# A change to a kernel

A Trainium2 kernel in raw Bass. Each change is traced through the code before it is run; then its result is given, and at the end why.

## The inputs

From the reference program:

~~~python
kernel_name = 'mk_gnn_resnorm_d1_gnn_r16_6e1e0a'
~~~

The reference program's inputs, by name, type and shape:

~~~text
x: float32 [3125, 128]
src: int32 [103125]
dst: int32 [103125]
L0_gnn_Wq1: float32 [128, 512]
L0_gnn_bq1: float32 [512]
L0_gnn_Wk1: float32 [128, 512]
L0_gnn_bk1: float32 [512]
L0_gnn_Wv1: float32 [128, 512]
L0_gnn_bv1: float32 [512]
L0_gnn_Ws1: float32 [128, 512]
L0_gnn_bs1: float32 [512]
L0_gnn_Wq2: float32 [512, 256]
L0_gnn_bq2: float32 [256]
L0_gnn_Wk2: float32 [512, 256]
L0_gnn_bk2: float32 [256]
L0_gnn_Wv2: float32 [512, 256]
L0_gnn_bv2: float32 [256]
L0_gnn_Ws2: float32 [512, 128]
L0_gnn_bs2: float32 [128]
~~~

## The kernel

This version passes the check below. Parts that the changes do not touch are left out, as marked.

~~~python
import math
from contextlib import ExitStack
import concourse.bass as bass
import concourse.mybir as mybir
F32 = mybir.dt.float32
F16 = mybir.dt.float16
BF16 = mybir.dt.bfloat16
I32 = mybir.dt.int32
ALU = mybir.AluOpType
ACT = mybir.ActivationFunctionType
AX = mybir.AxisListType
N = 3125
TP = 125
NT = N // TP
C = 128
H1, H2 = 4, 2
E = 103125
CE = 125
NCH = E // CE
CG = 11
CP = NCH // CG
PT = 4
PW = PT * TP
PIECES = [(a, min(a + PW, N)) for a in range(0, N, PW)]
NP = len(PIECES)
# ... lines 26 to 32 left out
EXP_PARTS = ((0, 1), (2, 3), (4, 5, 6))
LEAD = 5
NORM_GROUPS = ((0, 12), (12, 23), (23, NT))
STORES_AT = {(14, 0): ((0, 6),), (14, 1): ((6, 12),), (24, 1): ((12, 18),), (NT, 0): ((18, 23), (23, NT))}
# ... lines 37 to 60 stand in the diff
STEEP = 2.0 ** 100
NO_COUNT = 2.0 ** -60
SCALE = float(C) ** -0.5
TINY = 1e-30
# ... lines 65 to 72 left out
def wait(eng, sem, value):
    if not (isinstance(value, int) and value <= 0):
        eng.wait_ge(sem, value)
def blocks_in(cut):
    return range(cut[0] // C, -(-cut[1] // C))
def width_of(b):
    return min(C, N - b * C)
def build(nc, x, src, dst, Wq1, bq1, Wk1, bk1, Wv1, bv1, Ws1, bs1,
# ... lines 81 to 83 left out
    with ExitStack() as ctx:
        def sb(name, shape, dt=F32):
            return ctx.enter_context(nc.sbuf_tensor(name, shape, dt))
        ident = sb("ident", [C, C])
        s_seen = ctx.enter_context(nc.semaphore("wait_seen"))
        h_max = sb("h_max", [C, H1, NT, 1])
# ... lines 90 to 98 stand in the diff
                "Ws": sb1("Ws1_sb", [C, 1, H1 * C]),
                "bq": sb1("bq1_sb", [C, H1]),
                "bs": sb1("bs1_sb", [TP, H1 * C]),
            }
# ... lines 103 to 105 left out
        with ExitStack() as lay:
            def sb2(name, shape, dt=F32):
                return lay.enter_context(nc.sbuf_tensor(name, shape, dt))
# ... lines 109 to 117 left out
            xres = sb2("xres", [TP, NT, C])
# ... lines 119 to 121 left out
class Scales:
    def __init__(self, nc, sb, sem, layer, H, KC, W, v_row, bias_cols, v_back, abs_w, up, bank, ident):
        self.nc, self.H, self.KC, self.W = nc, H, KC, W
        self.v_row, self.cols = v_row, bias_cols
        self.v_back, self.abs_w, self.bank, self.ident = v_back, abs_w, bank, ident
# ... lines 127 to 129 left out
        self.up = up
        names = ("abs_weights", "feature_bounds", "bounds_summed", "ratio", "root", "scales", "scale_columns", "scaled")
        (self.s_abs, self.s_top, self.s_bound, self.s_ratio, self.s_root, self.s_up, self.s_colp, self.s_scaled) = (
            sem(f"{n}_ready{layer}") for n in names)
    def magnitudes(self, act):
        for i in range(3):
            act.activation(self.abs_w[:, i, :, :], self.W[i][:, :, :], ACT.Abs).then_inc(self.s_abs, 1)
            act.activation(self.abs_rows[:, i, :], self.v_row[:, :] if i == 2 else self.abs_rows[:, i, :], ACT.Abs).then_inc(self.s_abs, 1)
    def root(self, act):
        act.wait_ge(self.s_ratio, 1)
        act.activation(self.up[:, 0, :], self.up[:, 0, :], ACT.Sqrt).then_inc(self.s_root, 1)
    def bounds(self, pe):
        pe.wait_ge(self.s_abs, 6)
        pe.wait_ge(self.s_top, 1)
        for i in range(3):
# ... lines 145 to 147 left out
            last.then_inc(self.s_bound, 1)
# ... lines 149 to 162 left out
    def inverse(self, dve, link, to, of, sem=None):
        link(dve.tensor_scalar(to.bitcast(I32), of.bitcast(I32), -1, INVERSE, ALU.mult, ALU.add), sem)
# ... lines 165 to 168 left out
    def scale_bounds(self, dve, link):
        up, bound, H = self.up, self.abs_rows, self.H
        for i in range(3):
            dve.wait_ge(self.s_bound, i + 1)
            ins = dve.scalar_tensor_tensor(bound[:, i, :], self.bank[i][:, 0:H * C], TINY, bound[:, i, :], ALU.max, ALU.add)
# ... lines 174 to 176 left out
        dve.tensor_tensor(up[:, 0, :], bound[:, 1, :], up[:, 0, :], ALU.mult).then_inc(self.s_ratio, 1)
# ... lines 178 to 181 left out
    def scale_weights(self, dve, link):
        up, H = self.up, self.H
# ... lines 184 to 186 left out
        for i in (0, 2, 1):
            w = self.W[i]
            factor = up[:, i, :].unsqueeze(1).broadcast_to([C, self.KC, H * C])
            dve.tensor_tensor(w[:, :, :], w[:, :, :], factor, ALU.mult).then_inc(self.s_scaled, 1)
        dve.tensor_tensor(self.v_row[:, :], self.v_row[:, :], up[:, 2, :], ALU.mult).then_inc(self.s_scaled, 1)
    def scale_columns(self, dve, link):
        H = self.H
        dve.wait_ge(self.s_colp, 1)
        for i in range(2):
            b = self.cols[i]
            dve.tensor_tensor(b[:, :], b[:, :], self.bank[4][:, i * H:(i + 1) * H], ALU.mult).then_inc(self.s_scaled, 1)
# ... lines 198 to 203 stand in the diff
                         ident, L, mask_dram):
    xT, KT, V = L["featT"], L["KT"], L["V"]
    with ExitStack() as ctx:
        def sb(name, shape, dt=F32):
            return ctx.enter_context(nc.sbuf_tensor(name, shape, dt))
        def sem(name):
            return ctx.enter_context(nc.semaphore(name))
# ... lines 211 to 225 stand in the diff
        ones, ones_f = sb("ones", [CP, 1], BF16), sb("ones_f", [C, 1])
        window_dst = sb("window_dst", [C, WG])
        chunk_f, skip = sb("chunk_f", [C, WG]), sb("skip_in_chunk", [C, WG])
        chunk_i, start_i = sb("chunk_i", [C, WG], I32), sb("start_i", [C, WG], I32)
        inside, many = sb("inside", [C, 1]), sb("many", [1, 1], I32)
        def late(t0, n, dt):
            return V[:, t0:t0 + n, :, :, :].rearrange("p t h a c -> p (t h a c)").bitcast(dt)
# ... lines 233 to 250 stand in the diff
        slow_cols = [hot_flat[:, i * SH + WB * ROWS:(i + 1) * SH] for i in range(2 * SLOW)]
        banks = ctx.enter_context(nc.psum_tensor("mask_banks", [C, 8, 512], F32))
        bank = [banks[:, i, :] for i in range(8)]
        s_last = sem("chunk_ends_loaded")
        s_x, s_wk, s_bias, s_late = (sem(n) for n in ("x_loaded", "weights_loaded", "bias_loaded", "late_loaded"))
        s_ident0, s_ident, s_minus, s_const = (sem(n) for n in ("ident_zeroed", "ident_ready", "minus_ready", "const_ready"))
# ... lines 257 to 259 left out
        s_probe = [sem(f"probe{n}_loaded") for n in range(WG)]
        s_start = sem("start_ready")
        s_got = [[sem(f"window_{end}{n}_loaded") for n in range(WG)] for end in ("dst", "src")]
        s_list, s_lp = sem("edge_values_ready"), sem("edge_values_in_psum")
        s_rel = [sem("row_values_ready"), sem("column_values_ready")]
        s_in, s_inp, s_many = sem("inside_ready"), sem("inside_in_psum"), sem("many_ready")
# ... lines 266 to 271 stand in the diff
        s_ends, s_ends_list, s_ep, s_e = (sem(n) for n in ("edge_lists_loaded", "edge_lists_converted", "ends_in_psum", "ends_ready"))
        s_ghot, s_gfree, s_gcnt, s_glog, s_gstored = (sem(n) for n in (
# ... lines 274 to 287 stand in the diff
            return rel[:, kind, n * C * KW:(n + 1) * C * KW, :].rearrange("e (w k) two -> e w k two", k=KW)
        def psum_values(kind):
# ... lines 290 to 312 stand in the diff
            @block.sync
            def _(sp):
                with nc.allow_non_contiguous_dma("the last destination of each chunk"):
                    sp.dma_start(last_i[:, :], dst.rearrange("(p g e) -> p g e", p=CP, g=CG)[:, :, CE - 1:CE]
                                 .rearrange("p g one -> p (g one)")).then_inc(s_last, 16)
                for r0, r1 in ROW_SPLIT:
                    sp.dma_start(xres[r0:r1, :, :], x.rearrange("(t p) c -> p t c", p=TP)[r0:r1, :, :]).then_inc(s_x, 16)
# ... lines 320 to 331 stand in the diff
                act.dma_start(L["Wq"][:, 0, :], Wq).then_inc(s_wk, 16)
                act.dma_start(Wv_sb[:, 0, :], Wv).then_inc(s_wk, 16)
                for i, b in enumerate((bk, bq)):
                    act.dma_start(scales.abs_rows[:, i, :], b.partition_broadcast(C)).then_inc(s_rows, 16)
                act.dma_start(bv_sb[:, :], bv.partition_broadcast(C)).then_inc(s_rows, 16)
                with nc.allow_non_contiguous_dma("small bias columns"):
                    act.dma_start(bk_sb[:, :], bk.rearrange("(h c) -> c h", c=C)).then_inc(s_bias, 16)
                    act.dma_start(L["bq"][:, :], bq.rearrange("(h c) -> c h", c=C)).then_inc(s_bias, 16)
                act.dma_start(L["bs"][:, :], bs.partition_broadcast(TP)).then_inc(s_late, 16)
                act.dma_start(L["Ws"][:, 0, :], Ws).then_inc(s_late, 16)
                def column_values(n):
                    act.wait_ge(s_lp, n + 1)
# ... lines 344 to 359 stand in the diff
                    ins.then_inc((s_hi, s_lo)[part], 1)
                column_values(0)
                for n, g in enumerate(x_groups):
                    act.wait_ge(s_xtp, n + 1)
                    act.copy(xT[:, 0, g[0] * TP:(g[-1] + 1) * TP],
                             bank[EB[n % 2]][:, 0:len(g) * TP]).then_inc(s_xt, 1)
# ... lines 366 to 368 left out
                act.wait_ge(s_const, 5)
                for b in range(NBAT):
                    if b in LISTS_AT:
                        column_values(LISTS_AT.index(b) + 1)
                    if b == ROOT_AT:
                        scales.root(act)
# ... lines 375 to 391 stand in the diff
                    def general_store(b, u):
                        act.wait_ge(s_gcnt, b + 1)
# ... lines 394 to 403 stand in the diff
                            general_store(PAIRS * i + (u + 1), (u + 1) % PAIRS)
            @block.gpsimd
            def _(pool):
                pool.iota(first_dst[:, :], [[WD, NWP]], base=-int(MID), channel_multiplier=0,
                          allow_small_or_imprecise_dtypes=True).then_inc(s_const, 1)
                pool.memset(ones[:, :], 1.0).then_inc(s_const, 1)
                pool.iota(window_dst[:, :], [[WD * C, WG]], base=0, channel_multiplier=WD,
                          allow_small_or_imprecise_dtypes=True).then_inc(s_const, 1)
                pool.memset(ident[:, :], 0.0).then_inc(s_ident0, 1)
                pool.wait_ge(s_ident0, 1)
                pool.affine_select(out=ident[:, :], in_=ident[:, :], compare_op=ALU.not_equal, fill=1.0, base=0,
# ... lines 415 to 425 stand in the diff
                                            bass.IndirectOffsetOnAxis(ap=chunk_i[:, n:n + 1], axis=0)).then_inc(s_probe[n], 16)
                for n in range(WG):
                    pool.wait_ge(s_start, 1 if n == 0 else 2)
                    for which, ends in enumerate((dst, src)):
                        pool.indirect_dma_start(got[which][:, n * SLOTS:(n + 1) * SLOTS], None,
                                                ends.rearrange("(e one) -> e one", one=1),
                                                bass.IndirectOffsetOnAxis(ap=start_i[:, n:n + 1], axis=0)
# ... lines 433 to 442 stand in the diff
                def link(ins, sem=None):
                    chain[0] += sem is None
                    ins.then_inc(sem or s_dve, 1)
                    dve.wait_ge(sem or s_dve, chain[0] if sem is None else 1)
                dve.memset(zeros[:, :], 0.0).then_inc(s_log, PAIRS)
# ... lines 448 to 450 left out
                dve.wait_ge(s_const, 3)
# ... lines 452 to 456 left out
                def first_slots(g0, g1):
# ... lines 458 to 465 left out
                    link(dve.scalar_tensor_tensor(skip[:, g0:g1], chunk_f[:, g0:g1], float(CE), skip[:, g0:g1], ALU.mult, ALU.add))
                    dve.tensor_scalar(start_i[:, g0:g1], skip[:, g0:g1], float(E - SLOTS), None, ALU.min).then_inc(s_start, 1)
                def slot_values(g0, g1):
                    for n in range(g0, g1):
                        for which in range(2):
# ... lines 471 to 477 stand in the diff
                    dve.scalar_tensor_tensor(col_v[:, a:b], digit[:, a:b], -float(CB), got[1][:, a:b], ALU.mult, ALU.add).then_inc(s_list, 1)
# ... lines 479 to 504 stand in the diff
                    if b == LISTS_AFTER:
                        slot_values(1, WG)
                    if b - 1 in LISTS_AT:
                        row_values(LISTS_AT.index(b - 1) + 1)
                    if b == SCALE_AFTER:
                        dve.wait_ge(s_bias, 32)
# ... lines 511 to 523 stand in the diff
                def ends_on_partitions(which):
                    for n, (of, g0, g1) in enumerate(e_groups):
                        if of == which:
                            dve.wait_ge(s_ep, n + 1)
                            to = (row_of, col_of)[which].rearrange("e (p g) -> e g p", g=CG)[:, g0:g1, :]
                            dve.tensor_copy(to, bank[EB[n % 2]][0:CE, 0:(g1 - g0) * CP].rearrange("e (g p) -> e g p", p=CP)
                                            ).then_inc(s_e, 1)
                dve.wait_ge(s_many, 1)
                is_many = dve.value_load(many[0:1, 0:1], min_val=0, max_val=1)
                with dve.If(is_many > 0):
# ... lines 534 to 543 stand in the diff
                    dve.wait_ge(s_e, len(e_groups))
# ... lines 545 to 551 stand in the diff
                        ins.then_inc(s_ghot, 1)
                    with dve.Fori(0, NBAT) as b:
                        general_hots(b, 0, 0)
                        with dve.Fori(0, NCH // SLOW // 2) as c:
                            for u in range(2):
                                dve.wait_ge(s_gfree, b * (NCH // SLOW) + (2 * c + u + 1))
                                general_hots(b, 2 * c + u + 1, 1 - u)
                        dve.wait_ge(s_gfree, b * (NCH // SLOW) + NCH // SLOW)
            @block.tensor
            def _(pe):
                pe.wait_ge(s_const, 3)
                pe.wait_ge(s_below, CG)
# ... lines 564 to 568 left out
                def list_transposes(n):
                    pe.wait_ge(s_list, 2 if n == 0 else 4)
                    for i in range(2):
                        wait(pe, s_rel[i], n)
                    if n > 0:
                        pe.wait_ge(scales.s_ratio, 1)
                    for i, values in enumerate((row_v, col_v)):
                        for k in range(KW):
                            ins = pe.transpose(bank[LIST_BANKS[i]][:, k * C:(k + 1) * C],
                                               values[:, n * SLOTS + k * C:n * SLOTS + (k + 1) * C], ident[:, :])
                    ins.then_inc(s_lp, 1)
# ... lines 580 to 601 stand in the diff
                list_transposes(0)
                pe.wait_ge(s_x, 16 * len(ROW_SPLIT))
                for n, g in enumerate(x_groups):
                    wait(pe, s_xt, n - 1)
                    for t in g:
                        last_mm = pe.transpose(bank[EB[n % 2]][:, (t - g[0]) * TP:(t - g[0] + 1) * TP],
                                               xres[:, t, :], ident[0:TP, 0:TP])
                    last_mm.then_inc(s_xtp, 1)
                for b in range(NBAT):
                    u = b % PAIRS
# ... lines 612 to 624 stand in the diff
                        scales.columns(pe)
                    if b == CHECK_AFTER + 1:
                        pe.wait_ge(s_in, 1)
                        pe.wait_ge(s_const, 4)
# ... lines 629 to 646 stand in the diff
                        for g in range(g0, g1):
                            last_mm = pe.transpose(bank[EB[n % 2]][0:CE, (g - g0) * CP:(g - g0 + 1) * CP],
                                                   ends_f[:, which, g * CE:(g + 1) * CE], ident[0:CP, 0:CP])
                        last_mm.then_inc(s_ep, 1)
                    pe.wait_ge(s_e, len(e_groups))
# ... lines 652 to 664 stand in the diff
                            for half in range(2):
                                chunks(2 * c + half, half)
                        chunks(CS - 1, 0)
                        for j in range(BANKS_PER):
                            ins = pe.matmul(counts(u)[:, j, 0:1], zeros[:, 0:ROWS], zeros[:, 0:1], start=False, stop=True,
                                            skip_group_check=True)
                        ins.then_inc(s_gcnt, 1)
# ... lines 672 to 676 left out
def projections2(nc, x, bs2, xres, Wk, bk, Wv, bv, Wq, bq, Ws, L, hT_dram, h_max, ident):
    hT, KT, V = L["featT"], L["KT"], L["V"]
    with ExitStack() as ctx:
        def sb(name, shape, dt=F32):
            return ctx.enter_context(nc.sbuf_tensor(name, shape, dt))
        def sem(name):
            return ctx.enter_context(nc.semaphore(name))
        Wk_sb, Wv_sb = sb("Wk2_sb", [C, H1, H2 * C]), sb("Wv2_sb", [C, H1, H2 * C])
        bk_sb, bv_sb = sb("bk2_sb", [C, H2]), sb("bv2_sb", [C, H2 * C])
        up = sb("scale_up2", [C, 3, H2 * C])
        abs_w = sb("abs_w2", [C, 3, H1, H2 * C])
        k_now, v_now = sb("k_now2", [C, 2, JW]), sb("v_now2", [C, 2, H2, C])
        bank = [ctx.enter_context(nc.psum_tensor(f"proj_bank{i}", [C, 512], F32)) for i in range(5)]
        s_h = [sem(f"h_loaded{p}") for p in range(NP)]
# ... lines 691 to 697 left out
        scales = Scales(nc, sb, sem, 2, H2, H1, (Wk_sb, L["Wq"], Wv_sb), bv_sb,
                        (bk_sb, L["bq"]), L["v_back"], abs_w, up, bank, ident)
        with nc.Block() as block:
            @block.sync
            def _(sp):
                sp.dma_start(Wk_sb[:, :, :], Wk.rearrange("(k c) n -> c k n", c=C)).then_inc(s_w, 16)
                sp.dma_start(L["Wq"][:, :, :], Wq.rearrange("(k c) n -> c k n", c=C)).then_inc(s_w, 16)
                sp.dma_start(Wv_sb[:, :, :], Wv.rearrange("(k c) n -> c k n", c=C)).then_inc(s_w, 16)
                for i, b in enumerate((bk, bq)):
                    sp.dma_start(scales.abs_rows[:, i, :], b.partition_broadcast(C)).then_inc(s_rows, 16)
                sp.dma_start(bv_sb[:, :], bv.partition_broadcast(C)).then_inc(s_rows, 16)
                for p, (a, b) in enumerate(JPIECES):
                    sp.dma_start(hT[:, :, a:b], hT_dram[:, :, a:b]).then_inc(s_h[p], 16)
                for r0, r1 in ROW_SPLIT:
                    sp.dma_start(xres[r0:r1, :, :], x.rearrange("(t p) c -> p t c", p=TP)[r0:r1, :, :]).then_inc(s_x, 16)
                sp.dma_start(bs_sb[:, :], bs2.partition_broadcast(TP)).then_inc(s_x, 16)
            @block.scalar
            def _(act):
                with nc.allow_non_contiguous_dma("small bias columns"):
                    act.dma_start(bk_sb[:, :], bk.rearrange("(h c) -> c h", c=C)).then_inc(s_bias, 16)
                    act.dma_start(L["bq"][:, :], bq.rearrange("(h c) -> c h", c=C)).then_inc(s_bias, 16)
                act.dma_start(L["Ws"][:, :, :], Ws.rearrange("(k c) n -> c k n", c=C)).then_inc(s_late, 16)
# ... lines 720 to 723 left out
                scales.wait_scaled(act)
                for n in range(H2 * NP):
                    h, (a, b) = n % H2, JPIECES[n // H2]
                    act.wait_ge(s_kp, n + 1)
                    wait(act, s_klo, n - 1)
                    for to in (k_now[:, n % 2, 0:b - a], KT[:, h, 0, a:b]):
                        act.activation(to, bank[n % 2][:, 0:b - a], ACT.Identity, bias=bk_sb[:, h:h + 1]).then_inc(s_k, 1)
# ... lines 731 to 742 left out
            def _(dve):
                chain = [0]
                def link(ins, sem=None):
                    chain[0] += sem is None
                    ins.then_inc(sem or s_dve, 1)
                    dve.wait_ge(sem or s_dve, chain[0] if sem is None else 1)
# ... lines 749 to 795 left out
def attention(nc, layer, H, KC, L, mask_dram, ident, s_seen, done=(), hT_dram=None, h_max=None, xres=None, y=None, stats=None, out=None):
    featT, KT, V, v_back, Wq, Ws, bq = (L[n] for n in ("featT", "KT", "V", "v_back", "Wq", "Ws", "bq"))
    W = H * C if layer == 1 else C
    with ExitStack() as ctx:
        def sb(name, shape, dt=F32):
            return ctx.enter_context(nc.sbuf_tensor(f"{name}_l{layer}", shape, dt))
        def bank(name):
            return ctx.enter_context(nc.psum_tensor(f"{name}_l{layer}", [C, 512], F32))
        def sem(name):
            return ctx.enter_context(nc.semaphore(f"{name}_l{layer}"))
# ... lines 806 to 815 left out
        rows = sb("rows", [TP, W])
# ... lines 817 to 824 left out
        S = [bank(f"score{i}") for i in range(3)]
# ... lines 826 to 841 left out
        if layer == 1:
            s_rp, s_r, s_stored, s_top = (sem(n) for n in ("rowsT_in_psum", "rowsT_ready", "rowsT_stored", "largest_taken"))
# ... lines 844 to 867 left out
        def score_bank_back(h, p):
            banks = [(q + g) % 3 for g in range(2) for q in range(NP)]
# ... lines 870 to 879 left out
        with nc.Block() as block:
# ... lines 881 to 941 left out
            def _(pool):
# ... lines 943 to 947 left out
                def low_parts(s, h):
                    for p in range(ND):
                        a, b = CUTS[p]
                        half = half_of(p)
# ... lines 952 to 1066 left out
            def _(dve):
# ... lines 1068 to 1141 left out
                def tile(t, i, parity):
                    for h in range(H):
                        s = t * H + h
                        for k in range(NP):
# ... lines 1146 to 1168 left out
                            if k == 0 and h == 1:
                                dve.wait_ge(s_sp, t + 1)
                                wait(dve, s_out, t * H)
                                add = L["bs"][:, :] if layer == 1 else xres[:, bass.ds(t, 1), :].rearrange("p a c -> p (a c)")
# ... lines 1173 to 1200 left out
            def _(pe):
# ... lines 1202 to 1243 left out
                def values(s, h, q):
# ... lines 1245 to 1251 left out
                def flipped_values(s, h, p):
                    half = half_of(p)
# ... lines 1254 to 1311 left out
~~~

## The check

Each version is built for the chip and then run in the instruction-level simulator with its race detector on. The run must end, and the outputs must be finite and agree with the reference within bounds. A version can fail by a data race, a semaphore race, a deadlock, NaN or inf, wrong values, a read of memory that it has not written, or a refusal by the build. The simulator fills memory that was never written with NaN and refuses most reads of bytes that still belong to an earlier tile.

## Change 1, to the kernel above

~~~diff
--- before.py
+++ after.py
@@ -37,24 +37,26 @@
 NORMS_AT = {(13, h, k): (6 * h + k - 1,) for h in range(2) for k in range(1, 7)}
 NORMS_AT.update({(24, h, k): tuple(range(12 + 6 * h + k - 1, min(23, 12 + 6 * h + k))) for h in range(2) for k in range(1, 7)})
 ROW_SPLIT = ((0, 112), (112, TP))
-WD = 5
-CB = 128
+WD = 6
+CB = 150
 CA = -(-N // CB)
 ROWS = WD * CA
-ROW_PAD = ROWS + 1
-WB = 8
+WB = 6
 KW = 2
+PAIR = 2
+BIG = 1.5 * 2.0 ** 23
 NBAT = -(-N // (WD * WB))
 WG = 5
 NWP = WG * C
 SLOTS = KW * C
-BANKS_PER = WB * CB // 512
+PER_BANK = 512 // CB
+BANKS_PER = WB // PER_BANK
 PAIRS = 2
-LARGEST_AFTER, LISTS_AFTER, SCALE_AFTER, ROOT_AT, KV_FROM, CHECK_AFTER = 1, 3, 5, 7, 11, 20
-LISTS_AT = (9, 11, 13, 15)
-KV_EVERY = 5
+LARGEST_AFTER, LISTS_AFTER, BOUNDS_AT, SCALE_AFTER, ROOT_AT, KV_FROM, CHECK_AFTER = 1, 3, 4, 7, 8, 15, 17
+LISTS_AT = (10, 12, 14, 16)
 HOTS = 3
 LOGS = 3
+LOG_SPLIT = ((0, 112), (112, ROWS))
 SLOW = 3
 MID = 1600.0
 FAR = 300.0
@@ -90,9 +92,11 @@
         with ExitStack() as lay:
             def sb1(name, shape, dt=F32):
                 return lay.enter_context(nc.sbuf_tensor(name, shape, dt))
+            K_room = sb1("KT1", [C, H1 * 2 * N], F16)
             layer1 = {
                 "featT": sb1("xT", [C, 1, N]),
-                "KT": sb1("KT1", [C, H1, 2, N], F16),
+                "K_room": K_room,
+                "KT": K_room[:, :].rearrange("c (h a n) -> c h a n", h=H1, a=2),
                 "V": sb1("V1", [C, NT, H1, 2, C], F16),
                 "v_back": sb1("v_back1", [C, H1 * C]),
                 "Wq": sb1("Wq1_sb", [C, 1, H1 * C]),
@@ -198,6 +202,8 @@
         self.wait_scaled(dve)
     def wait_weights(self, eng):
         eng.wait_ge(self.s_scaled, 2)
+    def wait_rows(self, eng):
+        eng.wait_ge(self.s_scaled, 4)
     def wait_scaled(self, eng):
         eng.wait_ge(self.s_scaled, 6)
 def mask_and_projections(nc, x, src, dst, Wk, bk, Wv, bv, Wq, bq, Ws, bs,
@@ -211,15 +217,21 @@
         Wk_sb, Wv_sb = sb("Wk1_sb", [C, 1, H1 * C]), sb("Wv1_sb", [C, 1, H1 * C])
         bk_sb, bv_sb = sb("bk1_sb", [C, H1]), sb("bv1_sb", [C, H1 * C])
         abs_w = sb("abs_w1", [C, 3, 1, H1 * C])
-        x_rows = sb("x_rows", [C, NT * C])
-        xres = x_rows[0:TP, :].rearrange("p (t c) -> p t c", c=C)
-        up = x_rows[:, 0:3 * H1 * C].rearrange("c (i n) -> c i n", i=3)
+        k_room = L["K_room"][:, :].bitcast(F32)
+        xres = k_room[0:TP, 0:NT * C].rearrange("p (t c) -> p t c", c=C)
+        up_at = (H1 - 1) * N
+        up = k_room[:, up_at:up_at + 3 * H1 * C].rearrange("c (i n) -> c i n", i=3)
         minus = sb("minus_ident", [C, C], F16)
-        hot = sb("hot", [C, HOTS, WB * KW * (ROW_PAD + CB)], BF16)
+        hot = sb("hot", [C, HOTS, PAIR * WB * KW * (ROWS + CB)], BF16)
         rel = sb("rel", [C, 2, NWP * KW, 2], F16)
-        row_iota, col_iota = sb("row_iota", [C, ROW_PAD], F16), sb("col_iota", [C, CB], F16)
+        row_iota, col_iota = sb("row_iota", [C, ROWS], F16), sb("col_iota", [C, CB], F16)
         log = sb("log", [ROWS, LOGS, WB * CB])
-        zeros, ones_row = sb("zeros", [1, 512], BF16), sb("ones_row", [1, C])
+        zeros = sb("zeros", [1, 512], BF16)
+        pick = sb("pick", [96, C], BF16)
+        bias_parts = sb("bias_parts", [96, H1 * C], BF16)
+        bias_at = up_at + 3 * H1 * C
+        bias_left = k_room[0:96, bias_at:bias_at + H1 * C]
+        bias_high = [k_room[0:96, bias_at + (2 + i) * 256:bias_at + (3 + i) * 256].bitcast(BF16) for i in range(2, 4)]
         tiny = sb("tiny", [ROWS, 1])
         last_i, last = sb("last_i", [CP, CG], I32), sb("last", [CP, CG])
         first_dst = sb("first_dst", [CP, NWP], F16)
@@ -233,18 +245,18 @@
         below = V[0:CP, 0:7, :, :, :].rearrange("p t h a c -> p (t h a c)").bitcast(BF16)[:, 0:CG * NWP
                                                                    ].rearrange("p (g w) -> p g w", g=CG)
         got = [late(10, 3, I32)[:, 0:WG * SLOTS], late(13, 3, I32)[:, 0:WG * SLOTS]]
-        digit = late(16, 3, I32)[:, 0:WG * SLOTS]
+        digit = late(16, 3, F32)[:, 0:WG * SLOTS]
         row_v, col_v = late(19, 3, F32)[:, 0:WG * SLOTS], late(22, 3, F32)[:, 0:WG * SLOTS]
         probe = late(7, 2, I32)[:, 0:WG * CE]
         lower = late(0, 2, F32)[:, 0:WG * CE]
         valid = late(3, 3, F32)[:, 0:WG * SLOTS]
-        ends_i = x_rows[0:CP, 0:2 * CG * CE].bitcast(I32).rearrange("p (a n) -> p a n", a=2)
+        ends_i = hot[0:CP, 1, 0:4 * CG * CE].bitcast(I32).rearrange("p (a n) -> p a n", a=2)
         ends_f = ends_i.bitcast(F32)
-        high_i = hot[0:CP, 2, 0:2 * CG * CE].bitcast(I32)
+        high = hot[0:CP, 2, 0:2 * CG * CE].bitcast(F32)
         listed = rel[:, :, :, :].rearrange("e a n b -> e (a n b)").bitcast(F32)
         row_of, col_of = listed[0:CE, 0:NCH], listed[0:CE, NCH:2 * NCH]
-        batch_iota = sb("batch_iota", [CE, WB * ROWS], F16)
-        base = sb("base", [CE, NBAT])
+        batch_iota = abs_w[0:CE, 0, 0, 0:WB * ROWS // 2].bitcast(F16)
+        base = abs_w[0:CE, 1, 0, 0:NBAT]
         hot_flat = hot[0:CE, :, :].rearrange("e r n -> e (r n)")
         SH = WB * ROWS + CB
         slow_rows = [hot_flat[:, i * SH:i * SH + WB * ROWS] for i in range(2 * SLOW)]
@@ -266,6 +278,7 @@
         s_hot, s_cnt, s_log = sem("hot_ready"), sem("count_in_psum"), sem("logarithm_ready")
         s_stored = [sem(f"mask_stored{i}") for i in range(LOGS)]
         s_pad = sem("value_pad_cleared")
+        s_part, s_parts = sem("bias_part_chain"), sem("bias_parts_ready")
         s_up, s_hi = sem("unit_in_psum"), sem("unit_hi_ready")
         s_lowp, s_lo = sem("unit_low_in_psum"), sem("unit_low_ready")
         s_rows = sem("bias_rows_loaded")
@@ -274,14 +287,14 @@
             "general_hot_ready", "general_hot_free", "general_count_in_psum", "general_log_free", "general_mask_stored"))
         scales = Scales(nc, sb, sem, 1, H1, 1, (Wk_sb, L["Wq"], Wv_sb), bv_sb,
                         (bk_sb, L["bq"]), L["v_back"], abs_w, up, [bank[5], bank[6], bank[7], None, bank[6]], ident)
-        STORED = 16 * len(ROW_SPLIT)
         XG = 4
         x_groups = [range(a, min(a + XG, NT)) for a in range(0, NT, XG)]
         EG = 6
         e_groups = [(w, g, min(g + EG, CG)) for w in range(2) for g in range(0, CG, EG)]
         EB, LIST_BANKS, CHUNK_BANK = (5, 6), (7, 4), 4
-        HALF = WB * KW * ROW_PAD
-        CONSTS = 10
+        LOG_STORED = 16 * len(LOG_SPLIT)
+        HALF = PAIR * WB * KW * ROWS
+        CONSTS = 9
         KU = H1 * NP
         UNITS = KU + NT
         def window_values(kind, n):
@@ -290,23 +303,29 @@
             return (bank[LIST_BANKS[kind]][:, 0:KW * C].rearrange("e (k w) -> e w k", k=KW)
                     .unsqueeze(3).broadcast_to([C, C, KW, 2]))
         def row_hot(b, n):
-            return hot[:, b % HOTS, n * ROW_PAD:n * ROW_PAD + ROWS]
+            at = (b % PAIR * WB * KW + n) * ROWS
+            return hot[:, b // PAIR % HOTS, at:at + C]
         def col_hot(b, n):
-            return hot[:, b % HOTS, HALF + n * CB:HALF + (n + 1) * CB]
+            at = HALF + (b % PAIR * WB * KW + n) * CB
+            return hot[:, b // PAIR % HOTS, at:at + CB]
         def counts(u):
-            return banks[0:ROWS, BANKS_PER * u:BANKS_PER * (u + 1), :]
-        def window_counts(u, j):
-            return bank[BANKS_PER * u + j * CB // 512][0:ROWS, j * CB % 512:j * CB % 512 + CB]
+            return banks[0:ROWS, BANKS_PER * u:BANKS_PER * (u + 1), 0:PER_BANK * CB]
+        def window_counts(u, j, rows=C):
+            return bank[BANKS_PER * u + j // PER_BANK][0:rows, j % PER_BANK * CB:(j % PER_BANK + 1) * CB]
         def unit_bank(m):
             return bank[5 + m % 2]
-        def unit_at(b):
-            m = b - KV_FROM
-            return None if m < 0 or m % KV_EVERY == KV_EVERY - 1 else m - m // KV_EVERY
+        order = [("K", n) for n in range(KU - NT + 1)]
+        for t in range(NT):
+            order += [("V", t)] + ([("K", KU - NT + 1 + t)] if t < NT - 1 else [])
+        LAST_AT = NBAT - 2
+        unit_of = {KV_FROM + m * (LAST_AT - KV_FROM) // (UNITS - 1): m for m in range(UNITS)}
+        def low_of(b):
+            return next((m - 1 for c, m in unit_of.items() if c == b and m > 0), UNITS - 1 if b == LAST_AT + 1 else None)
         def unit_parts(m):
-            if m < KU:
-                h, (a, b) = m // NP, PIECES[m % NP]
+            kind, t = order[m]
+            if kind == "K":
+                h, (a, b) = t // NP, PIECES[t % NP]
                 return [unit_bank(m)[:, 0:b - a]] + [KT[:, h, i, a:b] for i in range(2)]
-            t = m - KU
             r = width_of(t)
             return ([unit_bank(m)[0:r, :].rearrange("p (h c) -> p h c", h=H1)] + [V[0:r, t, :, i, :] for i in range(2)])
         with nc.Block() as block:
@@ -320,12 +339,12 @@
                 blocks = mask_dram.rearrange("(w j) (a b) -> (j a) w b", j=WD, b=CB)
                 for b in range(NBAT):
                     sp.wait_ge(s_log, PAIRS + b + 1)
-                    for r0, r1 in ROW_SPLIT:
+                    for r0, r1 in LOG_SPLIT:
                         sp.dma_start(blocks[r0:r1, WB * b:WB * (b + 1), :],
                                      log[r0:r1, b % LOGS, :].rearrange("p (w b) -> p w b", b=CB)
                                      ).then_inc(s_stored[b % LOGS], 16)
                 for i in range(LOGS):
-                    sp.wait_ge(s_stored[i], STORED * len(range(i, NBAT, LOGS)))
+                    sp.wait_ge(s_stored[i], LOG_STORED * len(range(i, NBAT, LOGS)))
             @block.scalar
             def _(act):
                 act.dma_start(Wk_sb[:, 0, :], Wk).then_inc(s_wk, 16)
@@ -344,16 +363,19 @@
                     act.copy(window_values(1, n), psum_values(1)).then_inc(s_rel[1], 1)
                 def logarithm(b):
                     act.wait_ge(s_cnt, b + 1)
-                    wait(act, s_stored[b % LOGS], STORED * (b // LOGS))
+                    wait(act, s_stored[b % LOGS], LOG_STORED * (b // LOGS))
                     act.activation(log[:, b % LOGS, :].rearrange("p (a b) -> p a b", a=BANKS_PER), counts(b % PAIRS), ACT.Ln,
                                    bias=tiny[:, 0:1], scale=math.e).then_inc(s_log, 1)
                 def unit(m, part):
                     psum, *to = unit_parts(m)
                     act.wait_ge((s_up, s_lowp)[part], m + 1)
-                    if m == KU and part == 0:
+                    kind, t = order[m]
+                    if kind == "V" and part == 0:
                         act.wait_ge(s_pad, 1)
-                    if m < KU:
-                        h = m // NP
+                    if kind == "K":
+                        h = t // NP
+                        if h == H1 - 1:
+                            act.wait_ge(s_parts, 6)
                         ins = act.activation(to[part], psum, ACT.Identity, bias=bk_sb[:, h:h + 1])
                     else:
                         ins = act.copy(to[part], psum)
@@ -375,17 +397,16 @@
                     if b == KV_FROM:
                         scales.wait_scaled(act)
                     logarithm(b)
-                    m = unit_at(b)
-                    if m is not None and m < UNITS:
-                        unit(m, 0)
-                    if m is not None and 0 < m <= UNITS:
-                        unit(m - 1, 1)
+                    if b in unit_of:
+                        unit(unit_of[b], 0)
+                    if low_of(b) is not None:
+                        unit(low_of(b), 1)
                 act.wait_ge(s_late, 32)
                 act.wait_ge(s_many, 1)
                 is_many = act.value_load(many[0:1, 0:1], min_val=0, max_val=1)
                 with act.If(is_many > 0):
                     for i in range(LOGS):
-                        act.wait_ge(s_stored[i], STORED * len(range(i, NBAT, LOGS)))
+                        act.wait_ge(s_stored[i], LOG_STORED * len(range(i, NBAT, LOGS)))
                     for which, ends in enumerate((dst, src)):
                         act.dma_start(ends_i[:, which, :], ends.rearrange("(p n) -> p n", p=CP)).then_inc(s_ends, 16)
                     stores = mask_dram.rearrange("(n w j) (a b) -> n (j a) w b", w=WB, j=WD, b=CB)
@@ -394,10 +415,10 @@
                         act.activation(log[:, u, :].rearrange("p (a b) -> p a b", a=BANKS_PER), counts(u), ACT.Ln,
                                        bias=tiny[:, 0:1], scale=math.e).then_inc(s_glog, 1)
                         act.wait_ge(s_glog, b + (PAIRS + 1))
-                        for r0, r1 in ROW_SPLIT:
+                        for r0, r1 in LOG_SPLIT:
                             act.dma_start(stores[bass.ds(b, 1), r0:r1, :, :].rearrange("n p w b -> (n p) w b"),
                                           log[r0:r1, u, :].rearrange("p (w b) -> p w b", b=CB)).then_inc(s_gstored, 16)
-                        act.wait_ge(s_gstored, b * STORED + STORED)
+                        act.wait_ge(s_gstored, b * LOG_STORED + LOG_STORED)
                     general_store(0, 0)
                     with act.Fori(0, NBAT // PAIRS) as i:
                         for u in range(PAIRS):
@@ -415,11 +436,10 @@
                                    pattern=[[-1, C]], channel_multiplier=1).then_inc(s_ident, 1)
                 pool.memset(ones_f[:, :], 1.0).then_inc(s_const, 1)
                 pool.memset(tiny[:, :], NO_COUNT).then_inc(s_const, 1)
-                pool.iota(row_iota[:, :], [[1, ROW_PAD]], base=0, channel_multiplier=0,
+                pool.iota(row_iota[:, :], [[1, ROWS]], base=0, channel_multiplier=0,
                           allow_small_or_imprecise_dtypes=True).then_inc(s_const, 1)
                 pool.iota(col_iota[:, :], [[1, CB]], base=0, channel_multiplier=0,
                           allow_small_or_imprecise_dtypes=True).then_inc(s_const, 1)
-                pool.memset(ones_row[:, :], 1.0).then_inc(s_const, 1)
                 pool.wait_ge(s_chunk, 1)
                 for n in range(WG):
                     pool.indirect_dma_start(probe[:, n * CE:(n + 1) * CE], None, dst.rearrange("(c e) -> c e", e=CE),
@@ -433,10 +453,27 @@
                                                 ).then_inc(s_got[which][n], 16)
                 pool.wait_ge(s_ident, 1)
                 pool.tensor_scalar(minus[:, :], ident[:, :], -1.0, None, ALU.mult).then_inc(s_minus, 1)
-                pool.iota(batch_iota[:, :], [[1, WB * ROWS]], base=0, channel_multiplier=0,
+                pool.wait_ge(scales.s_bound, 3)
+                pool.iota(batch_iota, [[1, WB * ROWS]], base=0, channel_multiplier=0,
                           allow_small_or_imprecise_dtypes=True).then_inc(s_const, 1)
-                pool.iota(base[:, :], [[-WB * ROWS, NBAT]], base=0, channel_multiplier=0,
+                pool.iota(base, [[-WB * ROWS, NBAT]], base=0, channel_multiplier=0,
                           allow_small_or_imprecise_dtypes=True).then_inc(s_const, 1)
+                pool.memset(pick[:, :], 0.0).then_inc(s_part, 1)
+                pool.wait_ge(s_part, 1)
+                for i in range(3):
+                    pool.memset(pick[32 * i:32 * i + 1, :], 1.0).then_inc(s_parts, 1)
+                scales.wait_rows(pool)
+                pool.wait_ge(s_parts, 3)
+                bias = bv_sb[0:96, :]
+                pool.tensor_copy(bias_high[0], bias).then_inc(s_part, 1)
+                pool.wait_ge(s_part, 2)
+                pool.tensor_copy(bias_parts[0:32, :], bias_high[0][0:32, :]).then_inc(s_parts, 1)
+                pool.tensor_tensor(bias_left, bias, bias_high[0], ALU.subtract).then_inc(s_part, 1)
+                pool.wait_ge(s_part, 3)
+                pool.tensor_copy(bias_high[1], bias_left).then_inc(s_part, 1)
+                pool.wait_ge(s_part, 4)
+                pool.tensor_copy(bias_parts[32:64, :], bias_high[1][32:64, :]).then_inc(s_parts, 1)
+                pool.tensor_tensor(bias_parts[64:96, :], bias_left[64:96, :], bias_high[1][64:96, :], ALU.subtract).then_inc(s_parts, 1)
             @block.vector
             def _(dve):
                 chain = [0]
@@ -471,7 +508,8 @@
                             dve.wait_ge(s_got[which][n], 16)
                     G = g1 - g0
                     a, b = g0 * SLOTS, g1 * SLOTS
-                    link(dve.tensor_scalar(digit[:, a:b], got[1][:, a:b], int(math.log2(CB)), None, ALU.arith_shift_right))
+                    link(dve.tensor_scalar(digit[:, a:b], got[1][:, a:b], 1.0 / CB, 0.5 / CB - 0.5, ALU.mult, ALU.add))
+                    link(dve.tensor_scalar(digit[:, a:b], digit[:, a:b], BIG, BIG, ALU.add, ALU.subtract))
                     row3, dst3 = (v[:, a:b].rearrange("p (n e) -> p n e", n=G) for v in (row_v, got[0]))
                     link(dve.tensor_tensor(row3, dst3, window_dst[:, g0:g1].unsqueeze(2).broadcast_to([C, G, SLOTS]), ALU.subtract))
                     dve.scalar_tensor_tensor(row_v[:, a:b], row_v[:, a:b], float(CA), digit[:, a:b], ALU.mult, ALU.add).then_inc(s_list, 1)
@@ -479,26 +517,26 @@
                 def row_values(n):
                     dve.wait_ge(s_lp, n + 1)
                     dve.tensor_scalar(window_values(0, n), psum_values(0), -FAR, FAR, ALU.max, ALU.min).then_inc(s_rel[0], 1)
-                def batch(b):
-                    if b % (C // WB) == 0:
-                        for i in range(2):
-                            dve.wait_ge(s_rel[i], b * WB // C + 1)
-                    wait(dve, s_cnt, b - HOTS + 1)
-                    for kind, (iota, width) in enumerate(((row_iota, ROW_PAD), (col_iota, CB))):
-                        values = rel[:, kind, b * WB * KW:(b + 1) * WB * KW, :]
+                def hots(d):
+                    windows = range(d * PAIR * WB, min((d + 1) * PAIR, NBAT) * WB)
+                    for i in range(2):
+                        dve.wait_ge(s_rel[i], windows[-1] // C + 1)
+                    wait(dve, s_cnt, PAIR * (d - HOTS + 1))
+                    n = len(windows) * KW
+                    for kind, (iota, width) in enumerate(((row_iota, ROWS), (col_iota, CB))):
+                        values = rel[:, kind, windows[0] * KW:windows[0] * KW + n, :]
                         dve.tensor_tensor(
-                            hot[:, b % HOTS, kind * HALF:kind * HALF + WB * KW * width].rearrange(
-                                "e (n m two) -> e n m two", n=WB * KW, two=2),
-                            iota[:, :].rearrange("e (m two) -> e m two", two=2).unsqueeze(1).broadcast_to(
-                                [C, WB * KW, width // 2, 2]),
-                            values.unsqueeze(2).broadcast_to([C, WB * KW, width // 2, 2]), ALU.is_equal).then_inc(s_hot, 1)
+                            hot[:, d % HOTS, kind * HALF:kind * HALF + n * width].rearrange("e (n m two) -> e n m two", n=n, two=2),
+                            iota[:, :].rearrange("e (m two) -> e m two", two=2).unsqueeze(1).broadcast_to([C, n, width // 2, 2]),
+                            values.unsqueeze(2).broadcast_to([C, n, width // 2, 2]), ALU.is_equal).then_inc(s_hot, 1)
                 first_slots(0, 1)
                 first_slots(1, WG)
                 slot_values(0, 1)
                 row_values(0)
                 dve.wait_ge(s_const, 7)
                 for b in range(NBAT):
-                    batch(b)
+                    if b % PAIR == 0:
+                        hots(b // PAIR)
                     if b == LARGEST_AFTER:
                         dve.wait_ge(s_xt, len(x_groups))
                         scales.largest(dve, link, xT[:, :, :].rearrange("c k (t n) -> c k t n", n=TP))
@@ -511,13 +549,13 @@
                         scales.scale_bounds(dve, link)
                     if b == ROOT_AT + 1:
                         scales.scale_weights(dve, link)
-                    if b == ROOT_AT + 3:
+                    if b == ROOT_AT + 5:
                         scales.scale_columns(dve, link)
                     if b == CHECK_AFTER:
                         link(dve.tensor_scalar(valid, row_v, float(ROWS), None, ALU.is_lt))
                         link(dve.scalar_tensor_tensor(valid, row_v, 0.0, valid, ALU.is_ge, ALU.mult))
                         dve.tensor_reduce(inside[:, :], valid, AX.X, ALU.add).then_inc(s_in, 1)
-                    if b == CHECK_AFTER + 2:
+                    if b == CHECK_AFTER + 4:
                         dve.wait_ge(s_inp, 1)
                         dve.tensor_scalar(many[:, :], bank[CHUNK_BANK][0:1, 511:512], float(E), None, ALU.is_lt).then_inc(s_many, 1)
                         dve.memset(V[:, NT - 1, :, :, :], 0.0).then_inc(s_pad, 1)
@@ -534,10 +572,11 @@
                     dve.wait_ge(s_ends, 32)
                     dve.wait_ge(s_cnt, NBAT)
                     dve.wait_ge(s_const, CONSTS)
-                    link(dve.tensor_scalar(high_i, ends_i[:, 1, :], int(math.log2(CB)), None, ALU.arith_shift_right))
-                    dve.scalar_tensor_tensor(ends_f[:, 0, :], ends_i[:, 0, :], float(CA), high_i, ALU.mult, ALU.add
+                    link(dve.tensor_scalar(high, ends_i[:, 1, :], 1.0 / CB, 0.5 / CB - 0.5, ALU.mult, ALU.add))
+                    link(dve.tensor_scalar(high, high, BIG, BIG, ALU.add, ALU.subtract))
+                    dve.scalar_tensor_tensor(ends_f[:, 0, :], ends_i[:, 0, :], float(CA), high, ALU.mult, ALU.add
                                              ).then_inc(s_ends_list, 1)
-                    dve.scalar_tensor_tensor(ends_f[:, 1, :], high_i, -float(CB), ends_i[:, 1, :], ALU.mult, ALU.add
+                    dve.scalar_tensor_tensor(ends_f[:, 1, :], high, -float(CB), ends_i[:, 1, :], ALU.mult, ALU.add
                                              ).then_inc(s_ends_list, 1)
                     for which in range(2):
                         ends_on_partitions(which)
@@ -545,7 +584,7 @@
                     def general_hots(b, c, u):
                         for i in range(SLOW):
                             chunk = c * SLOW + i
-                            dve.tensor_scalar(slow_rows[u * SLOW + i], batch_iota[:, :], row_of[:, bass.ds(chunk, 1)],
+                            dve.tensor_scalar(slow_rows[u * SLOW + i], batch_iota, row_of[:, bass.ds(chunk, 1)],
                                               base[:, bass.ds(b, 1)], ALU.subtract, ALU.is_equal)
                             ins = dve.tensor_scalar(slow_cols[u * SLOW + i], col_iota[0:CE, :], col_of[:, bass.ds(chunk, 1)],
                                                     None, ALU.is_equal)
@@ -580,22 +619,24 @@
                 def unit(m):
                     wait(pe, s_lo, m - 1)
                     psum = unit_bank(m)
-                    if m < KU:
-                        h, (a, b) = m // NP, PIECES[m % NP]
+                    kind, t = order[m]
+                    if kind == "K":
+                        h, (a, b) = t // NP, PIECES[t % NP]
                         ins = pe.matmul(psum[:, 0:b - a], Wk_sb[:, 0, h * C:(h + 1) * C], xT[:, 0, a:b], start=True, stop=True,
                                         skip_group_check=True)
                     else:
-                        t = m - KU
                         r = width_of(t)
+                        pe.wait_ge(s_parts, 6)
                         pe.matmul(psum[0:r, :], xT[:, 0, t * C:t * C + r], Wv_sb[:, 0, :], start=True, stop=False,
                                   skip_group_check=True)
-                        ins = pe.matmul(psum[0:r, :], ones_row[:, 0:r], bv_sb[0:1, :], start=False, stop=True,
+                        ins = pe.matmul(psum[0:r, :], pick[:, 0:r], bias_parts[:, :], start=False, stop=True,
                                         skip_group_check=True)
                     ins.then_inc(s_up, 1)
                 def unit_low(m):
                     psum, hi, _ = unit_parts(m)
                     pe.wait_ge(s_hi, m + 1)
-                    r = C if m < KU else width_of(m - KU)
+                    kind, t = order[m]
+                    r = C if kind == "K" else width_of(t)
                     pe.matmul(psum, minus[0:r, 0:r], hi, start=False, stop=True, skip_group_check=True).then_inc(s_lowp, 1)
                 pe.wait_ge(s_ident, 1)
                 pe.wait_ge(s_chunk, 1)
@@ -612,13 +653,13 @@
                     if b in LISTS_AT:
                         list_transposes(LISTS_AT.index(b) + 1)
                     pe.wait_ge(s_log, b + 1)
-                    pe.wait_ge(s_hot, 2 * b + 2)
+                    pe.wait_ge(s_hot, 2 * (b // PAIR) + 2)
                     for j in range(WB):
                         for k in range(KW):
                             ins = pe.matmul(window_counts(u, j), row_hot(b, j * KW + k), col_hot(b, j * KW + k),
                                             start=k == 0, stop=k == KW - 1, skip_group_check=True)
                     ins.then_inc(s_cnt, 1)
-                    if b == SCALE_AFTER - 1:
+                    if b == BOUNDS_AT:
                         pe.wait_ge(s_xt, len(x_groups))
                         scales.bounds(pe)
                     if b == ROOT_AT + 2:
@@ -629,18 +670,17 @@
                         pe.wait_ge(s_rel[1], WG)
                         pe.matmul(bank[CHUNK_BANK][0:1, 511:512], inside[:, :], ones_f[:, :], start=True, stop=True).then_inc(s_inp, 1)
                     if b == KV_FROM:
-                        scales.wait_scaled(pe)
+                        scales.wait_weights(pe)
                         pe.wait_ge(s_minus, 1)
-                        pe.wait_ge(s_const, 8)
-                    m = unit_at(b)
-                    if m is not None and m < UNITS:
-                        unit(m)
-                    if m is not None and 0 < m <= UNITS:
-                        unit_low(m - 1)
+                    if b in unit_of:
+                        unit(unit_of[b])
+                    if low_of(b) is not None:
+                        unit_low(low_of(b))
                 pe.wait_ge(s_many, 1)
                 is_many = pe.value_load(many[0:1, 0:1], min_val=0, max_val=1)
                 with pe.If(is_many > 0):
                     pe.wait_ge(s_log, NBAT + PAIRS)
+                    pe.wait_ge(s_lo, UNITS)
                     for n, (which, g0, g1) in enumerate(e_groups):
                         pe.wait_ge(s_ends_list, 1 + which)
                         wait(pe, s_e, n - 1)
@@ -652,13 +692,13 @@
                     def general_batch(b, u):
                         pe.wait_ge(s_glog, b + 1)
                         for j in range(BANKS_PER):
-                            pe.matmul(counts(u)[:, j, :], zeros[:, 0:ROWS], zeros[:, :], start=True, stop=False, skip_group_check=True)
+                            pe.matmul(counts(u)[:, j, :], zeros[:, 0:ROWS], zeros[:, 0:PER_BANK * CB], start=True, stop=False, skip_group_check=True)
                         CS = NCH // SLOW
                         def chunks(c, half):
                             pe.wait_ge(s_ghot, b * CS + (c + 1))
                             for i in range(SLOW):
                                 for j in range(WB):
-                                    ins = pe.matmul(window_counts(u, j), slow_rows[half * SLOW + i][:, j * ROWS:(j + 1) * ROWS],
+                                    ins = pe.matmul(window_counts(u, j, ROWS), slow_rows[half * SLOW + i][:, j * ROWS:(j + 1) * ROWS],
                                                     slow_cols[half * SLOW + i], start=False, stop=False, skip_group_check=True)
                             ins.then_inc(s_gfree, 1)
                         with pe.Fori(0, CS // 2) as c:
~~~

### Trace

1. Hunks in order.
 - Constants: WD 6, CB 150, WB 6, PAIR 2, new step positions, LOG_SPLIT.
 - KT becomes a view of `K_room`.
 - `wait_rows` (s_scaled 4) is new.
 - `xres`, `up` and the bias scratch move into K_room; `hot` is re-laid; `pick` and `bias_parts` are new.
 - `ends_i` and `high` go into hot slots 1 and 2; `batch_iota` and `base` go into `abs_w`.
 - s_part and s_parts are new; CONSTS is 9.
 - `row_hot`, `col_hot`, `counts`, `window_counts` and the K/V unit order change.
 - Store counts use LOG_STORED; act waits s_parts; Pool builds the bias parts.
 - DVE rounds to get the digit and makes hots in pairs; PE waits, V bias matmul and the general path follow.

2. Derived numbers. CA = ceil(3125/150) = 21, ROWS = 126, NBAT = ceil(3125/36) = 87, 522 windows of NWP = 640. PER_BANK = 3, BANKS_PER = 2, so `counts(u)` is [126, 2, 450] in banks 0-3, and `log` has 900 columns, which splits as 2 x 450. Window 5 sits in columns 300:450 of its bank, below 512. The mask's shape line is left out. The store grouping "(j a)" merges when a row is 21*150 long.

3. Hot layout. HALF = 2*6*2*126 = 3024, and the slot is 24*276 = 6624 elements. `row_hot` takes 128 columns from a 126-wide window. Does the surplus read unwritten bytes? For odd b, n=11: at = 23*126 = 2898, end 3026, which is two elements of the column half, written by the second hot instruction. PE waits s_hot >= 2*(b//2)+2, so both are in. Last trip, b=86, d=43, slot 1: one batch, n=12, 1512 elements written; n=11 reads 1386:1514, and 1512:1514 hold values of d=40. They are finite and land in PSUM partitions 126 and 127, which `counts` never reads.

4. Slot reuse: `wait(dve, s_cnt, PAIR*(d-HOTS+1))`. For d=3 it waits for 2, batches 0 and 1 done; for d=43, it waits for 82, batches 80 and 81 (d=40) done. The increment is on the last matmul. The Trainium skill's TensorE page states that matmuls complete in program order, so no reader of the slot remains.

5. PSUM accumulation. k=0 has start=True and k=1 adds. The next window's start clears bits of the same bank, but the earlier window has already received both terms; the PSUM page says only bits are cleared, not data. The general path zeroes 0:450 once and then only accumulates.

6. Digit. round((s+0.5)/150-0.5): s=150k gives k-0.4967, s=150k+149 gives k+0.4967; both round to k, with a margin far above fp32 error. Adding and subtracting 1.5*2^23 leaves an integer. row = (dst-window)*21+digit is at least 0 and under 126 exactly inside the window. `first_dst` reaches 6*639-1600 = 2234 in F16, an even value above 2048, so exact. A window averages 198 edges against 256 slots; should one overflow, `many` sends the run to the general path.

7. Lists. Group 1 is needed from windows 120..131, d=10, b=20; row_values(1) comes at DVE b=11 and the column at act b=10. Last group: windows[-1]=521 wants s_rel 5, supplied at b=16/17. PE at b=14 wants s_rel 3: DVE b=13 and act b=12 supply it after s_lp 3 from PE b=12. No cycle appears.

8. Scales. PE bounds at b=4 wait s_top from DVE b=1. DVE b=7 makes s_ratio, act b=8 the root, DVE b=9 scales weights, PE b=10 columns, DVE b=13 finishes with `self.wait_scaled(dve)`. hots(4) at DVE b=8 needs only s_cnt 4, hots(6) needs 8. Each producer is reachable.

9. PE now waits only s_scaled 2 at b=15. Could unit(1) overwrite bank 6 while scale_columns reads it? Unit 1 is at 15+70//52 = 16. PE has already passed s_hot 16 at b=14, which hots(7) raises after DVE b=13, and DVE itself waited for s_scaled 6 there. Bank 6 is free by then. Wk and Wv are the first two scaled, matching the count 2.

10. Unit map: KU=28, UNITS=53; positions run from 15 to 85, spacing at least 1, so no key collides; the final low part is at 86. Order: K 0..3, V 0, K 4, ..., K 27, V 24: 28+25 = 53. unit(m) waits s_lo m-1, supplied by act at unit m-1's batch.

11. V units start at m=4, b=20. Act waits s_pad from DVE b=21. Does DVE get there? hots(10) needs s_cnt 16 and s_inp comes from PE b=18; neither needs act at b=20. The aliases of V (`row_v`, `col_v`, `valid`) had their last readers before s_inp, so both the pad memset and V writes follow them.

12. K_room: 12500 fp32 words. xres is 0:3200 (head 0 and 75 words of head 1), read by PE transposes that act has drained before b=15. `up` is 9375:10911, bias_left 10911:11423, bias_high 11935:12447; all lie in head 3 and inside the tensor. Head 3 writes wait s_scaled 6 and s_parts 6.

13. s_parts: three memsets, copy, copy, subtract = 6. s_part steps 1, 2, 3, 4, each waited before the dependent Pool instruction, which answers the GPSIMD page's warning that cores are not ordered. pick rows 0, 32, 64 are one, others zero; bias_parts rows 0:96 are all written, so the K=96 matmul sums high, middle and rest. bv_sb is broadcast to 128 partitions and read after s_scaled 4. Partition starts are 0, 32, 64, and operands are SBUF.

14. abs_w reuse: Pool waits s_bound 3, the last reader's increment. 756 F16 fill 378 of 512 words; base takes 87 words. s_const: seven early, two here, equal to CONSTS 9. The hots need only 7, so no cycle through bounds.

15. General path: slow operands end at 6*906 = 5436, inside slot 0's 6624; ends_i uses 5500 of slot 1, high 2750 of slot 2. Act waits for all stores before the loads, hence for all counts. PE waits s_lo 53 before banks 5 and 6. 1+2*43 = 87 batches; 2*137+1 = 275 chunk groups.

16. Space: hot +15360 B, x_rows -12800, log -1488, batch_iota and base about -2316, ones_row -512, pick and bias_parts +1280: about 0.4 KiB less. Store counts: 2 pieces, 32 per batch, matching LOG_STORED.

17. No fault emerges. The riskiest new access is the overlapped 128-column `row_hot`, closed by `pe.wait_ge(s_hot, 2 * (b // PAIR) + 2)` and by `counts` stopping at ROWS; next is bank 6 under the weaker wait, closed by the same line. The forecast is a pass, with remaining doubt in the left-out mask shape and consumer lines.

Verdict before the run: it passes the check (chance of passing: 83 in 100).

### Result

The version passed the check. It also gave the right result on a Trainium2 chip.

## Why change 1 passed

A near version failed with a data race:

~~~text
RaceCondition: Serialization hazard (Pool instruction with Q7 core 0 writing SBUF partitions 32-47 then Pool instruction with Q7 core 2 writing SBUF partitions 32-47): the earlier instruction is Pool instruction #35 and engine Pool is only synchronized with Pool instructions through #33 when the current instruction issues; two Q7 cores both reading, or both writing, the same 16 SBUF partitions at the same time can corrupt data and hang the Pool engine (seen on trn2 hardware). Make the Pool engine wait for the earlier instruction's completion before it issues the current one.
Earlier instruction:
[cut]
~~~

From that version to this one:

~~~diff
--- before.py
+++ after.py
@@ -45,5 +45,5 @@
 KW = 2
 PAIR = 2
-BIG = 2.0 ** 23
+BIG = 1.5 * 2.0 ** 23
 NBAT = -(-N // (WD * WB))
 WG = 5
@@ -464,4 +464,5 @@
                     pool.memset(pick[32 * i:32 * i + 1, :], 1.0).then_inc(s_parts, 1)
                 scales.wait_rows(pool)
+                pool.wait_ge(s_parts, 3)
                 bias = bv_sb[0:96, :]
                 pool.tensor_copy(bias_high[0], bias).then_inc(s_part, 1)
@@ -680,4 +681,5 @@
                 with pe.If(is_many > 0):
                     pe.wait_ge(s_log, NBAT + PAIRS)
+                    pe.wait_ge(s_lo, UNITS)
                     for n, (which, g0, g1) in enumerate(e_groups):
                         pe.wait_ge(s_ends_list, 1 + which)
~~~

The easiest place to break is Pool's new bias block. A Pool compute instruction counts its Q7 cores from its operand's start partition. So `pool.memset(pick[32 * i:32 * i + 1, :], 1.0)` with i=1 has core 0 writing in partitions 32-47, while `pool.tensor_copy(bias_high[0], bias)`, starting at 0, has core 2 writing there. The tiles differ and no data passes between them, yet two cores write the same 16 partitions. The rule comes from the message; the GPSIMD page adds that consecutive Pool instructions are no barrier between cores.

Here `pool.wait_ge(s_parts, 3)` stands before that copy. The near version lacked it. The other two lines that differ, `BIG` and `pe.wait_ge(s_lo, UNITS)`, are used by the Vector and Tensor engines and do not order these Pool instructions. Its message names exactly core 0, then core 2, on 32-47, with Pool synchronized through #33. Likely #33 is the full `pick` memset, covered by `pool.wait_ge(s_part, 1)`, and #35 the i=1 memset.

The rest of the block holds. The copy into `bias_parts[32:64, :]` follows `s_part` 4, so the 96-partition copy is complete. The last subtract, starting at 64, writes partitions 64-95, and the unwaited copy before it writes 32-63. The unwaited copy into `bias_parts[0:32, :]` and the next subtract both start at 0, so each core keeps its own partitions.

The trace in hindsight. The forecast was right, but its reasons close the decisive risk only in part. Step 13 comes nearest. Its "each waited before the dependent Pool instruction" is true of `s_part`, but its conclusion "which answers the GPSIMD page's warning" does not reach two cores that both write the same 16 partitions. The `s_part` waits 1, 2, 3 and 4 do not cover the three `pick` memsets, which increment `s_parts`, before the copy to `bias_high[0]`: wait 1 stands ahead of the memsets, and waits 2, 3 and 4 come after that copy. The copy to `bias_high[0]` does not depend on them by data and still needs `pool.wait_ge(s_parts, 3)`. That step counted those memsets toward 6 but never mentioned this wait or the core map. The other steps' counts recompute correctly. Step 2 left the mask's shape open; the passing result settles it. The general path of step 15 is not shown to have been run.

To carry over. When Pool compute instructions with different start partitions are added, map each one's Q7 cores from its own start, and check that any two whose different cores touch the same 16 partitions have a completion wait between them, even when the tiles are unrelated.
